# A change to a kernel

A Trainium2 kernel in Tile. Each change is traced through the code before it is run; then its result is given, and at the end why.

## The inputs

From the reference program:

~~~python
kernel_name = 'mk_conv_seq_d2_conv_nchw128_68a323'
~~~

The reference program's inputs, by name, type and shape:

~~~text
x: float32 [4, 128, 128, 128]
L0_conv_ln1_g: float32 [128]
L0_conv_ln1_b: float32 [128]
L0_conv_w_qkv: float32 [128, 384]
L0_conv_w_out: float32 [128, 128]
L0_conv_b_out: float32 [128]
L0_conv_ln2_g: float32 [128]
L0_conv_ln2_b: float32 [128]
L0_conv_w_p0: float32 [128, 256]
L0_conv_b_p0: float32 [256]
L0_conv_dw_k: float32 [256, 1, 5, 5]
L0_conv_bn_g: float32 [256]
L0_conv_bn_b: float32 [256]
L0_conv_w_p2: float32 [256, 128]
L0_conv_b_p2: float32 [128]
L1_conv_w1: float32 [128, 128, 3, 3]
L1_conv_w2: float32 [128, 128, 3, 3]
L1_conv_gamma1: float32 [128]
L1_conv_beta1: float32 [128]
L1_conv_gamma2: float32 [128]
L1_conv_beta2: float32 [128]
~~~

## The kernel

This version passes the check below. Parts that the changes do not touch are left out, as marked.

~~~python
from contextlib import ExitStack
import concourse.bass as bass
import concourse.tile as tile
from concourse import bass_isa, mybir
from concourse.masks import make_identity
from concourse._compat import with_exitstack
F32 = mybir.dt.float32
F8 = mybir.dt.float8e4
AF = mybir.ActivationFunctionType
ALU = mybir.AluOpType
AX = mybir.AxisListType
P = 128
HEADS = 4
HD = P // HEADS
RS = 16
STEP = RS - 2
NR = (P - RS) // STEP + 1
NT = RS * RS
RB = 4
NBLK = P // RB
QW = P + 2
LN_EPS = 1e-5
BN_EPS = 1e-5
ROUND = 12582912.0
N_TAPS = 25
MAX_SCORE = 64.0
NU = 2
UR = P // NU
GR = 16
CW = P // 2 + 2
NCK = 8
def row_chunks(start, stop, n=RB):
    return [(r, min(n, stop - r)) for r in range(start, stop, n)]
@with_exitstack
# ... lines 35 to 61 left out
):
    nc = tc.nc
    B = x.shape[0]
    PSUM = bass.MemoryType.PSUM
    tag = "s" if safe else "f"
    const = ctx.enter_context(tc.tile_pool(name=f"const_{tag}", bufs=1))
    dram = ctx.enter_context(
        tc.tile_pool(name=f"dram_{tag}", bufs=1, space=bass.MemoryType.DRAM)
    )
    xf_d = [dram.tile([P, P * P], F32, name=f"xf_d{b}") for b in range(B)]
    y2_d = [
        [dram.tile([UR + 4, 2, 2 * P, CW], F32, name=f"y2_d{b}{u}") for u in range(NU)]
        for b in range(B)
    ]
    cv_d = [dram.tile([P // GR, 2 * P, GR * P], F32, name=f"cv_d{b}") for b in range(B)]
    dw_d = dram.tile([NCK, P, 16 * 3 * 32], F32, name="dw_d")
    id_d = [dram.tile([P, P * P], F32, name=f"id_d{b}") for b in range(B)]
    def vector(v, name):
        n = v.shape[0] // P
        t = const.tile([P, n], F32, name=name)
        nc.sync.dma_start(out=t, in_=v.rearrange("(h p) -> p h", p=P))
        return t
    nc.scalar.preload_act_table_set("natural_log_exp_and_others")
    ident = const.tile([P, P], F32, name="ident")
    make_identity(nc, ident)
    avg = const.tile([P, P], F32, name="avg")
    nc.vector.memset(avg, 1.0 / P)
    center = const.tile([P, P], F32, name="center")
    nc.vector.tensor_scalar(center, ident, -1.0 / P, None, ALU.add)
    ones = const.tile([P, HD], F32, name="ones")
    nc.vector.memset(ones, 1.0)
    eps_t = const.tile([P, 1], F32, name="eps_t")
    nc.vector.memset(eps_t, LN_EPS)
    mhalf = const.tile([P, 2], F32, name="mhalf")
    nc.vector.memset(mhalf, -0.5)
    wqkv = const.tile([P, 3 * P], F32, name="wqkv")
    nc.sync.dma_start(out=wqkv, in_=w_qkv)
    g1, b1 = vector(ln1_g, "g1"), vector(ln1_b, "b1")
    wo = const.tile([P, P], F32, name="wo")
    nc.sync.dma_start(out=wo, in_=w_out)
    bo = vector(b_out, "bo")
    g2, b2 = vector(ln2_g, "g2"), vector(ln2_b, "b2")
    wp0 = const.tile([P, 2, P], F32, name="wp0")
    nc.sync.dma_start(out=wp0, in_=w_p0.rearrange("p (h m) -> p h m", h=2))
    bp0 = vector(b_p0, "bp0")
    bng, bnb = vector(bn_g, "bng"), vector(bn_b, "bnb")
    wp2 = const.tile([P, 2, P], F32, name="wp2")
    nc.sync.dma_start(out=wp2, in_=w_p2.rearrange("(h p) m -> p h m", p=P))
    bp2 = vector(b_p2, "bp2")
    ga1, be1 = vector(gamma1, "ga1"), vector(beta1, "be1")
    ga2, be2 = vector(gamma2, "ga2"), vector(beta2, "be2")
    with (
        tc.tile_pool(name=f"prep_{tag}", bufs=1) as prep,
        tc.tile_pool(name=f"ps_p_{tag}", bufs=1, space=PSUM) as ps_p,
    ):
        nc.vector.tensor_scalar(wqkv[:, :P], wqkv[:, :P], float(HD) ** -0.5, None, ALU.mult)
        pb = ps_p.tile([P, 8], F32, name="pb")
        qb = const.tile([P, 1], F32, name="qb")
        nc.tensor.matmul(pb[:, 0:1], wqkv[:, :P], b1, start=True, stop=True)
        nc.vector.tensor_copy(qb, pb[:, 0:1])
        bv = prep.tile([P, 1], F32, name="bv")
        nc.tensor.matmul(pb[:, 1:2], wqkv[:, 2 * P :], b1, start=True, stop=True)
        nc.vector.tensor_copy(bv, pb[:, 1:2])
        nc.tensor.matmul(pb[:, 2:3], wo, bv, start=True, stop=True)
        nc.vector.tensor_tensor(bo, pb[:, 2:3], bo, ALU.add)
        for h in range(2):
            nc.tensor.matmul(pb[:, 3 + h : 4 + h], wp0[:, h, :], b2, start=True, stop=True)
        nc.vector.tensor_tensor(bp0, pb[:, 3:5], bp0, ALU.add)
        nc.vector.tensor_scalar(wqkv, wqkv, g1, None, ALU.mult)
        nc.vector.tensor_scalar(wp0, wp0, g2, None, ALU.mult)
        if not safe:
            sq = prep.tile([P, 2 * P], F32, name="sq")
            nc.vector.tensor_tensor(sq, wqkv[:, : 2 * P], wqkv[:, : 2 * P], ALU.mult)
            all1 = prep.tile([P, P], F32, name="all1")
            nc.vector.memset(all1, 1.0)
            pn = ps_p.tile([P, 2 * P], F32, name="pn")
            nc.tensor.matmul(pn, all1, sq, start=True, stop=True)
            norm = prep.tile([P, 2 * HEADS], F32, name="norm")
            nc.vector.tensor_reduce(
                norm, pn.rearrange("p (h d) -> p h d", d=HD), AX.X, ALU.add
            )
            mask = prep.tile([P, HEADS], F32, name="mask")
            nc.vector.tensor_reduce(
                mask, ident.rearrange("p (h d) -> p h d", d=HD), AX.X, ALU.add
            )
            qb2 = prep.tile([P, 1], F32, name="qb2")
            nc.vector.tensor_tensor(qb2, qb, qb, ALU.mult)
            nc.vector.tensor_scalar(mask, mask, qb2, None, ALU.mult)
            pq = ps_p.tile([P, HEADS], F32, name="pq")
            nc.tensor.matmul(pq, all1, mask, start=True, stop=True)
            bound = prep.tile([P, HEADS], F32, name="bound")
            nc.vector.tensor_scalar(bound, norm[:, :HEADS], float(P), None, ALU.mult)
            nc.vector.tensor_tensor(bound, pq, bound, ALU.add)
            nc.vector.tensor_tensor(bound, bound, norm[:, HEADS:], ALU.mult)
            top = prep.tile([P, 1], F32, name="top")
            nc.vector.tensor_reduce(top, bound, AX.X, ALU.max)
            nc.vector.tensor_scalar(
                flag, top[0:1, :], MAX_SCORE**2 / (2.0 * P), None, ALU.is_ge
            )
    wq, kscale = [], []
    with tc.tile_pool(name=f"wprep_{tag}", bufs=2) as wprep:
        for n, w in enumerate((w1, w2)):
            wf = wprep.tile([P, 9 * P], F32, name="wf")
            nc.sync.dma_start(out=wf, in_=w)
            am = wprep.tile([P, 1], F32, name="am")
            nc.vector.tensor_reduce(am, wf, AX.X, ALU.max, apply_absolute_value=True)
            alpha = wprep.tile([P, 1], F32, name="alpha")
            nc.gpsimd.partition_all_reduce(alpha, am, P, bass_isa.ReduceOp.max)
            nc.vector.tensor_scalar(alpha, alpha, 1e-12, None, ALU.add)
            ks = const.tile([P, 1], F32, name=f"kscale{n}")
            nc.vector.tensor_scalar(ks, alpha, 1.0 / 105.0, None, ALU.mult)
            ra = wprep.tile([P, 1], F32, name="ra")
# ... lines 174 to 177 left out
            q = const.tile([P, 9, P], F8, name=f"wq{n}")
# ... lines 179 to 183 left out
    quad = const.tile([P, HEADS], F32, name="quad")
    nc.vector.tensor_reduce(quad, ident.rearrange("p (q d) -> p q d", d=32), AX.X, ALU.add)
    with (
        tc.tile_pool(name=f"dwp_{tag}", bufs=1) as dwp,
        tc.tile_pool(name=f"ps_w_{tag}", bufs=4, space=PSUM) as ps_w,
    ):
        zero = dwp.tile([P, 2 * 2 * 2 * CW], F32, name="zero")
# ... lines 191 to 196 left out
        dwk = dwp.tile([P, 2, N_TAPS], F32, name="dwk")
        nc.sync.dma_start(out=dwk, in_=dw_k.rearrange("(h p) o i j -> p h (o i j)", p=P))
        pk = ps_w.tile([P, 2 * P], F32, name="pw")
        for h in range(2):
            nc.tensor.transpose(pk[:N_TAPS, h * P : (h + 1) * P], dwk[:, h, :], ident)
        taps = dwp.tile([N_TAPS, 2 * P], F32, name="taps")
        nc.vector.tensor_copy(taps, pk[:N_TAPS])
        pick = dwp.tile([N_TAPS, 35, 7], F32, name="pick")
# ... lines 205 to 208 left out
        wst = dwp.tile([P, NCK, 16, 3, 32], F32, name="wst")
        ms = [dwp.tile([N_TAPS, 2, 32, 2], F32, name=f"m{n}") for n in range(4)]
        for m in ms:
            nc.gpsimd.memset(m, 0.0)
        for n in range(3 * 32):
            s, ro, eo = n // 32, n % 32 // 2, n % 2
            m = ms[n % 4]
            for half in range(2):
                nc.vector.tensor_copy(
                    m[:, half, : GR + 4, :],
                    pick[:, 15 - ro : 15 - ro + GR + 4, 2 * s - eo + 1 : 2 * s - eo + 3],
                )
            pw = ps_w.tile([P, 2 * P], F32, name="pw")
            nc.tensor.matmul(pw, m.rearrange("t a r e -> t (a r e)"), taps, start=True, stop=True)
            for half in range(2):
                hs = slice(64 * half, 64 * half + 64)
                o = wst[hs, :, :, s, 2 * ro + eo]
                i_ = pw[hs].rearrange("p (k a c) -> p k a c", k=NCK, a=2)[:, :, half, :]
                if half:
                    nc.scalar.copy(o, i_)
                else:
                    nc.vector.tensor_copy(o, i_)
        for k in range(NCK):
            nc.sync.dma_start(out=dw_d[k], in_=wst[:, k].rearrange("p c s m -> p (c s m)"))
    bands = [(b, i) for b in range(B) for i in range(NR)]
    units = [(b, u) for b in range(B) for u in range(NU)]
    st0 = const.tile([P, NCK, 2, 4, len(units), 6], F32, name="st0")
    with ExitStack() as actx:
        pool = lambda name, bufs, **k: actx.enter_context(
            tc.tile_pool(name=f"{name}_{tag}", bufs=bufs, **k)
        )
        xp, rp, yp, op = pool("xp", 3), pool("rp", 2), pool("yp", 2), pool("op", 2)
        y2p, up, cp = pool("y2p", 2), pool("up", 2), pool("cp", 2)
        work, att, attn_t = pool("work", 2), pool("att", 2 if safe else 3), pool("attn_t", 2 if safe else 3)
        small = pool("small", 6)
        ps_s, ps_o, ps_m = (pool(n, k, space=PSUM) for n, k in (("ps_s", 1), ("ps_o", 1), ("ps_m", 3)))
        xb, yr, qs, kr, ob = {}, {}, {}, {}, {}
        def normalise(src, n, dst):
            held = {}
            def head():
                pc = ps_m.tile([P, 512], F32, name="pm")
                nc.tensor.matmul(pc[:, :n], center, src(), start=True, stop=True)
                sq = work.tile([P, 512], F32, name="sq")
                nc.scalar.activation(sq[:, :n], pc[:, :n], AF.Square)
                held["pc"], held["sq"] = pc, sq
            def tail():
                pv = ps_m.tile([P, 512], F32, name="pm")
                nc.tensor.matmul(pv[:, :n], avg, held["sq"][:, :n], start=True, stop=True)
                rstd = work.tile([P, 512], F32, name="rstd")
                nc.scalar.activation(rstd[:, :n], pv[:, :n], AF.Ln, bias=eps_t)
                nc.scalar.activation(rstd[:, :n], rstd[:, :n], AF.Exp, scale=-0.5)
                nc.vector.tensor_tensor(dst(), held["pc"][:, :n], rstd[:, :n], ALU.mult)
            return [head, tail]
        def rows_of(t, r, n):
            return t[:, r : r + n, :].rearrange("p r c -> p (r c)")
        def windows(a, n):
            a = a[:, : n * P]
            return bass.AP(a.tensor, a.offset, [a.ap[0], [STEP, NR], [P, n], [1, RS]])
        def load_rows(pool, name, t, r, n):
            b, i = bands[t]
            xt = pool.tile([P, 512], F32, name=name)
            nc.sync.dma_start(
                out=xt[:, : n * P].rearrange("p (r c) -> p r c", c=P),
                in_=x[b, :, i * STEP + r : i * STEP + r + n, :],
            )
            return xt
        def row_blocks(t):
            return row_chunks(0 if bands[t][1] == 0 else 2, RS)
        def load_ahead(t, r):
            blocks = row_blocks(t)
            at = [r_ for r_, _ in blocks].index(r) + 2
            if at < len(blocks):
                xb[t, blocks[at][0]] = load_rows(xp, "xt", t, *blocks[at])
            elif t + 1 < len(bands):
                nxt = row_blocks(t + 1)[at - len(blocks)]
                xb[t + 1, nxt[0]] = load_rows(xp, "xt", t + 1, *nxt)
        def ln1_steps(t):
            b, i = bands[t]
            def begin():
                qs[t] = yp.tile([P, RS, P], F32, name="q")
                if i:
                    nc.gpsimd.tensor_copy(rows_of(qs[t], 0, 2), rows_of(qs[t - 1], RS - 2, 2))
                for held, name in ((yr, "yr"), (kr, "kr")):
                    held[t] = yp.tile([P, NR, RS, RS], F32, name=name)
                    if i:
                        nc.gpsimd.tensor_copy(
                            held[t][:, :, 0:2, :], held[t - 1][:, :, RS - 2 :, :]
                        )
            steps = [begin]
            for r, n in row_blocks(t):
                held = {}
                def xn(n=n, held=held):
                    held["xn"] = work.tile([P, 512], F32, name="xn")
                    return held["xn"][:, : n * P]
                steps += normalise(lambda r=r, n=n: xb.pop((t, r))[:, : n * P], n * P, xn)
                def project(r=r, n=n, held=held):
                    load_ahead(t, r)
                    xh = held["xn"]
                    nc.gpsimd.tensor_copy(yr[t][:, :, r : r + n, :], windows(xh, n))
                    for m in range(2):
                        pm = ps_m.tile([P, 512], F32, name="pm")
                        nc.tensor.matmul(
                            pm[:, : n * P], wqkv[:, m * P : (m + 1) * P], xh[:, : n * P],
                            start=True, stop=True,
                        )
                        if m:
                            nc.scalar.copy(kr[t][:, :, r : r + n, :], windows(pm, n))
                        else:
                            nc.scalar.activation(
                                rows_of(qs[t], r, n), pm[:, : n * P], AF.Identity, bias=qb
                            )
                steps.append(project)
            return steps
        def post_steps(t):
            b, i = bands[t]
            last = i == NR - 1
            rows = RS if last else STEP
            def begin():
                o = ob[t]
                if i:
                    nc.gpsimd.tensor_tensor(o[:, 0:2, :], o[:, 0:2, :], ob[t - 1][:, RS - 2 :, :], ALU.add)
                    nc.gpsimd.tensor_scalar(o[:, 0:2, :], o[:, 0:2, :], 0.5, 1.0, ALU.mult, ALU.mult)
                seam = o[:, :rows, STEP : STEP * NR].rearrange("p r (j c) -> p r j c", c=STEP)[:, :, :, 0:2]
                nc.gpsimd.tensor_scalar(seam, seam, 0.5, 1.0, ALU.mult, ALU.mult)
            steps = [begin]
            for r, n in row_chunks(0, rows):
                held = {}
                def project(r=r, n=n, held=held):
                    pm = ps_m.tile([P, 512], F32, name="pm")
                    nc.tensor.matmul(pm[:, : n * P], wo, rows_of(ob[t], r, n), start=True, stop=True)
                    xr = load_rows(rp, "xr", t, r, n)
                    xf = work.tile([P, 512], F32, name="xf")
                    nc.vector.scalar_tensor_tensor(
                        xf[:, : n * P], pm[:, : n * P], bo, xr[:, : n * P], ALU.add, ALU.add
                    )
                    nc.sync.dma_start(
                        out=xf_d[b][:, (i * STEP + r) * P : (i * STEP + r + n) * P], in_=xf[:, : n * P]
                    )
                    held["xf"] = xf
                def xn(n=n, held=held):
                    held["xn"] = work.tile([P, 512], F32, name="xn")
                    return held["xn"][:, : n * P]
                def p0(r=r, n=n, held=held):
                    row = i * STEP + r
                    for h in range(2):
                        pm = ps_m.tile([P, 512], F32, name="pm")
                        nc.tensor.matmul(
                            pm[:, : n * P], wp0[:, h, :], held["xn"][:, : n * P], start=True, stop=True
                        )
                        y = y2p.tile([P, RB, 2, CW], F32, name=f"y2_{h}")
                        nc.gpsimd.memset(y[:, :, :, 0:1], 0.0)
                        nc.gpsimd.memset(y[:, :, :, CW - 1 :], 0.0)
                        nc.scalar.activation(
                            y[:, :n, :, 1 : CW - 1],
                            pm[:, : n * P].rearrange("p (r c e) -> p r e c", r=n, e=2),
                            AF.Identity, bias=bp0[:, h : h + 1],
                        )
                        for u in range(NU):
                            a, z = max(row, u * UR - 2), min(row + n, (u + 1) * UR + 2)
                            if a < z:
                                nc.sync.dma_start(
                                    out=y2_d[b][u][
                                        a - u * UR + 2 : z - u * UR + 2, :, h * P : (h + 1) * P, :
                                    ].rearrange("r e p x -> p (r e) x"),
                                    in_=y[:, a - row : z - row].rearrange("p r e x -> p (r e) x"),
                                )
                steps.append(project)
                steps += normalise(lambda n=n, held=held: held["xf"][:, : n * P], n * P, xn)
                steps.append(p0)
            return steps
        def conv_steps(n):
            b, u = units[n]
            steps, U = [], {}
            def load(k):
                ut = up.tile([P, 4, 16, CW], F32, name="u")
                wt = up.tile([P, 16, 3, 32], F32, name="w")
                nc.sync.dma_start(out=wt.rearrange("p c s m -> p (c s m)"), in_=dw_d[k])
                for half in range(2):
                    ch = 32 * k + 16 * half
                    for a, z in ((0, GR), (GR, GR + 4)):
                        nc.sync.dma_start(
                            out=ut[64 * half + 2 * a : 64 * half + 2 * z].rearrange(
                                "p g c x -> p g (c x)"
                            ),
                            in_=bass.AP(
                                y2_d[b][u].tensor,
                                y2_d[b][u][a, 0, ch, 0:1].offset,
                                [[2 * P * CW, 2 * (z - a)], [GR * 2 * 2 * P * CW, 4], [1, 16 * CW]],
                            ),
                        )
                U[k] = ut, wt
            def pair(k, jj):
                ut, wt = U[k]
                pc = [ps_m.tile([P, 2, 256], F32, name="pm") for _ in range(2)]
                for j in range(2):
                    for s in range(3):
                        for half in range(2):
                            hs = slice(64 * half, 64 * half + 2 * GR + 8)
                            for q in range(4):
                                c = 8 * jj + 4 * j + q
                                nc.tensor.matmul(
                                    pc[half][32 * q : 32 * q + 32, j, :].rearrange(
                                        "p (g x) -> p g x", g=4
# ... lines 412 to 415 left out
                for half in range(2):
                    cv = cp.tile([P, 2, 4, 64], F32, name=f"c{half}")
# ... lines 418 to 431 left out
            for k in range(NCK):
                def one(k=k):
                    if k == 0:
                        load(0)
                    if k + 1 < NCK:
                        load(k + 1)
                    pair(k, 0)
                steps += [one, lambda k=k: pair(k, 1)]
            return steps
        def attention(t):
            b, i = bands[t]
            S = {}
            def begin():
                ob[t] = op.tile([P, RS, P], F32, name="ob")
            def queries(j, hs, r=0, n=RS):
                return qs[t][hs, r : r + n, j * STEP : j * STEP + RS]
            def region(src, j):
                return src[t][:, j].rearrange("p r c -> p (r c)")
            def values_in(j):
                pv = ps_m.tile([P, 2, P], F32, name="pm")
                for c in range(2):
                    nc.tensor.matmul(
                        pv[:, c, :], region(yr, j)[:, c * P : (c + 1) * P], wqkv[:, 2 * P :], start=True, stop=True
                    )
                v = attn_t.tile([P, 2, P], F32, name="v")
                nc.scalar.copy(v, pv)
                S["v", j] = v
            def scores(j):
                sc = [ps_s.tile([P, 2, 2, NT], F32, name=f"sc{p}") for p in range(2)]
                for kc in range(2):
                    for h in range(HEADS):
                        hs = slice(h * HD, (h + 1) * HD)
                        nc.tensor.matmul(
                            sc[h // 2][:, h % 2, kc, :].rearrange("p (r c) -> p r c", c=RS),
                            region(kr, j)[hs, kc * P : (kc + 1) * P], queries(j, hs),
                            start=True, stop=True,
                        )
                S["pt", j] = []
                for p in range(2):
                    pt = att.tile([P, 2, 2, NT], F32, name="pt")
                    nc.scalar.activation(pt, sc[p], AF.Exp)
                    S["pt", j].append(pt)
            def scores_safe(j):
                S["pt", j] = [att.tile([P, 2, 2, NT], F32, name="pt") for p in range(2)]
                qt = attn_t.tile([P, NT], F32, name="rd")
# ... lines 477 to 479 left out
                for h in range(HEADS):
                    hs = slice(h * HD, (h + 1) * HD)
                    sc = ps_s.tile([P, 2, 2, NT], F32, name=f"sc{h % 2}")
# ... lines 483 to 488 left out
                    nmax = small.tile([P, 2], F32, name="nmax")
                    nc.vector.tensor_reduce(nmax, sc[:, 0], AX.X, ALU.max, negate=True)
                    pr = attn_t.tile([P, 2, NT], F32, name="pr")
                    den = small.tile([P, 2], F32, name="den")
# ... lines 493 to 502 left out
                    for kc in range(2):
                        for c in range(2):
                            nc.tensor.transpose(
                                sc[:, 1, kc, c * P : (c + 1) * P], pr[:, c, kc * P : (kc + 1) * P], ident
                            )
                    nc.scalar.copy(S["pt", j][h // 2][:, h % 2], sc[:, 1])
            def values(j):
                pt, v = S.pop(("pt", j)), S.pop(("v", j))
                po = ps_o.tile([P, 2, NT], F32, name="po")
                for m in range(1 if safe else 2):
                    for kc in range(2):
                        for h in range(HEADS):
                            hs = slice(h * HD, (h + 1) * HD)
                            nc.tensor.matmul(
                                po[hs, m, :], ones if m else v[:, kc, hs], pt[h // 2][:, h % 2, kc, :],
                                start=(kc == 0), stop=(kc == 1),
                            )
                o, po_ = ob[t], po[:, 0, :].rearrange("p (r c) -> p r c", c=RS)
                new = o[:, :, j * STEP + 2 if j else 0 : j * STEP + RS]
                part = attn_t.tile([P, RS, 2], F32, name="part")
                if safe:
                    nc.vector.tensor_copy(new, po_[:, :, 2 if j else 0 :])
                    if j:
                        nc.vector.tensor_copy(part, po_[:, :, 0:2])
                else:
                    rd = attn_t.tile([P, NT], F32, name="rd")
                    nc.vector.reciprocal(rd, po[:, 1, :])
                    rd_ = rd.rearrange("p (r c) -> p r c", c=RS)
                    nc.vector.tensor_tensor(new, po_[:, :, 2 if j else 0 :], rd_[:, :, 2 if j else 0 :], ALU.mult)
                    if j:
                        nc.vector.tensor_tensor(part, po_[:, :, 0:2], rd_[:, :, 0:2], ALU.mult)
                if j:
                    seam = o[:, :, j * STEP : j * STEP + 2]
                    nc.gpsimd.tensor_tensor(seam, seam, part, ALU.add)
            steps = []
            for s in range(NR + 1):
                def one(s=s):
                    if s == 0:
                        begin()
                    if s < NR:
                        (scores_safe if safe else scores)(s)
                def two(s=s):
                    if s < NR:
                        values_in(s)
                    if s:
                        values(s - 1)
                steps += [one, two]
            return steps
        def interleave(main, *others):
            at = [0] * len(others)
            for n, step in enumerate(main):
                step()
                for m, other in enumerate(others):
                    upto = len(other) * (n + 1) // len(main)
                    for s in other[at[m] : upto]:
                        s()
                    at[m] = upto
        T = len(bands)
        todo, done = [], 0
        for n_, blk in enumerate(row_blocks(0)[:2]):
            xb[0, blk[0]] = load_rows(xp, "xt", 0, *blk)
        for s in ln1_steps(0):
            s()
        for t in range(T):
            side = post_steps(t - 1) if t >= 1 else []
            side += ln1_steps(t + 1) if t + 1 < T else []
            conv = []
            if t >= 2:
                b, i = bands[t - 2]
                if i == 4:
                    todo += conv_steps(2 * b)
                    share = -(-len(todo) // 4)
                elif i == NR - 1:
                    todo += conv_steps(2 * b + 1)
                    share = -(-len(todo) // 5)
                if todo:
                    conv, todo = todo[:share], todo[share:]
            interleave(attention(t), side, conv)
        interleave(post_steps(T - 1), todo)
        for s in conv_steps(len(units) - 1):
            s()
    def batchnorm(stats, n, gamma, beta, ks, name):
        mv = const.tile([P, n, 2], F32, name=f"mv{name}")
        for h in range(n):
            nc.vector.bn_aggr(mv[:, h, :], stats[h].rearrange("p c s -> p (c s)"))
        return affine(mv[:, :, 0], mv[:, :, 1], n, gamma, beta, ks, name)
    def affine(mean, var, n, gamma, beta, ks, name):
        rs = const.tile([P, n], F32, name=f"rs{name}")
        if ks is None:
            nc.vector.tensor_scalar(rs, var, BN_EPS, None, ALU.add)
        else:
            nc.vector.tensor_scalar(rs, var, ks, None, ALU.mult)
            nc.vector.tensor_scalar(rs, rs, ks, BN_EPS, ALU.mult, ALU.add)
        nc.gpsimd.tensor_tensor(rs, rs, mhalf[:, :n], ALU.pow)
        scale = const.tile([P, n], F32, name=f"scale{name}")
        nc.vector.tensor_tensor(scale, rs, gamma, ALU.mult)
        if ks is not None:
            nc.vector.tensor_scalar(scale, scale, ks, None, ALU.mult)
        shift = const.tile([P, n], F32, name=f"shift{name}")
        nc.vector.tensor_tensor(shift, mean, scale, ALU.mult)
        nc.vector.tensor_tensor(shift, beta, shift, ALU.subtract)
        return scale, shift
    mv0 = const.tile([P, 2, 2], F32, name="mv0")
    with (
        tc.tile_pool(name=f"bn0_{tag}", bufs=1) as bn0,
        tc.tile_pool(name=f"ps_q_{tag}", bufs=1, space=PSUM) as ps_q,
    ):
        nk = NCK * 2 * 4
        mv = bn0.tile([P, 2, nk], F32, name="mvp")
# ... lines 612 to 614 left out
        sq = bn0.tile([P, nk], F32, name="sqp")
        nc.vector.tensor_tensor(sq, mv[:, 0, :], mv[:, 0, :], ALU.mult)
        nc.vector.tensor_tensor(mv[:, 1, :], mv[:, 1, :], sq, ALU.add)
        all1 = bn0.tile([P, 1], F32, name="all1")
        nc.vector.memset(all1, 1.0 / 32)
        pq = ps_q.tile([P, 2, 2], F32, name="pq")
        for m in range(2):
            ex = bn0.tile([P, nk, 4], F32, name=f"ex{m}")
# ... lines 623 to 631 left out
        sq0 = bn0.tile([P, 2], F32, name="sq0")
# ... lines 633 to 635 left out
    st1 = const.tile([P, B * NBLK, 6], F32, name="st1")
    st2 = const.tile([P, B * NBLK, 6], F32, name="st2")
    q1p = ctx.enter_context(tc.tile_pool(name="q1p", bufs=1))
    ps_c = ctx.enter_context(tc.tile_pool(name="ps_c", bufs=4, space=PSUM))
    def padded(pool, name):
        q = pool.tile([P, QW, QW], F8, name=name)
        nc.gpsimd.memset(q[:, 0, :], 0.0)
        nc.gpsimd.memset(q[:, QW - 1, :], 0.0)
        nc.gpsimd.memset(q[:, 1 : QW - 1, 0:1], 0.0)
        nc.gpsimd.memset(q[:, 1 : QW - 1, QW - 1 :], 0.0)
        return q
    def conv3x3(q, w, k):
        pc = ps_c.tile([P, RB, P], F32, name="pc")
        for t in range(9):
            dy, dx = divmod(t, 3)
            nc.tensor.matmul(
                pc, w[:, t, :], q[:, k * RB + dy : k * RB + dy + RB, dx : dx + P],
                start=(t == 0), stop=(t == 8),
            )
        return pc
    def stats_of(st, n, pc):
        nc.vector.bn_stats(st[:, n, :], pc.rearrange("p r c -> p (r c)"))
    blocks = [(b, k) for b in range(B) for k in range(NBLK)]
    q1 = [padded(q1p, f"q1_{b}") for b in range(B)]
    with (
        tc.tile_pool(name="ld", bufs=3) as ld,
        tc.tile_pool(name="bw", bufs=2) as bw,
        tc.tile_pool(name="ps_b", bufs=2, space=PSUM) as ps_b,
    ):
        loaded = {}
        def load(n):
            b, k = blocks[n]
            px = slice(k * RB * P, (k + 1) * RB * P)
            cv = ld.tile([P, 2, RB * P], F32, name="cv")
# ... lines 670 to 675 left out
            xf = ld.tile([P, RB * P], F32, name="xfl")
            nc.sync.dma_start(out=xf, in_=xf_d[b][:, px])
            loaded[n] = cv, xf
        def first_stats(n):
            b, k = blocks[n]
            stats_of(st1, n, conv3x3(q1[b], wq[0], k))
        load(0)
        load(1)
        for n, (b, k) in enumerate(blocks):
# ... lines 685 to 687 left out
            ge = bw.tile([P, 2, RB * P], F32, name="ge")
# ... lines 689 to 695 left out
            pb = ps_b.tile([P, RB * P], F32, name="pb")
            for h in range(2):
                nc.tensor.matmul(pb, wp2[:, h, :], ge[:, h, :], start=(h == 0), stop=(h == 1))
            y = ld.tile([P, RB * P], F32, name="y")
            nc.vector.scalar_tensor_tensor(y, pb, bp2, xf, ALU.add, ALU.add)
            nc.sync.dma_start(out=id_d[b][:, k * RB * P : (k + 1) * RB * P], in_=y)
            a = bw.tile([P, RB * P], F32, name="a")
# ... lines 703 to 715 left out
    q2p = ctx.enter_context(tc.tile_pool(name="q2p", bufs=1))
    q2 = [padded(q2p, f"q2_{b}") for b in range(B)]
    ew = ctx.enter_context(tc.tile_pool(name="ew", bufs=3))
    for n, (b, k) in enumerate(blocks):
        pc = conv3x3(q1[b], wq[0], k)
        a = ew.tile([P, RB * P], F32, name="a")
# ... lines 722 to 733 left out
    def load_id(n):
        b, k = blocks[n]
        t = ew.tile([P, RB * P], F32, name="idt")
        nc.sync.dma_start(out=t, in_=id_d[b][:, k * RB * P : (k + 1) * RB * P])
        idt[n] = t
    load_id(0)
    load_id(1)
    for n, (b, k) in enumerate(blocks):
        if n + 2 < len(blocks):
            load_id(n + 2)
        pc = conv3x3(q2[b], wq[1], k)
        z = ew.tile([P, RB * P], F32, name="z")
# ... lines 746 to 750 left out
def conv_seq_kernel(tc: tile.TileContext, *args: bass.AP):
    nc = tc.nc
    with tc.tile_pool(name="flag", bufs=1) as fp:
        flag = fp.tile([1, 1], mybir.dt.int32, name="flag")
        layers(tc, False, flag, *args)
        large = nc.values_load(flag[0:1, 0:1])
        with tc.If(large > 0):
            layers(tc, True, flag, *args)
_INS = [
# ... lines 760 to 764 left out
def kernel(**inputs):
# ... lines 766 to 772 left out
    for name in _INS:
# ... lines 774 to 779 left out
        args.append(nc.dram_tensor(f"in_{name}_dram", a.shape, _mybir.dt.from_np(a.dtype), kind="ExternalInput").ap())
    args.append(nc.dram_tensor("out_0_dram", tuple(inputs["x"].shape), _mybir.dt.float32, kind="ExternalOutput").ap())
# ... lines 782 to 786 left out
~~~

## The check

Each version is built for the chip and then run in the instruction-level simulator with its race detector on. The run must end, and the outputs must be finite and agree with the reference within bounds. A version can fail by a data race, a semaphore race, a deadlock, NaN or inf, wrong values, a read of memory that it has not written, or a refusal by the build. The simulator fills memory that was never written with NaN and refuses most reads of bytes that still belong to an earlier tile. Tile gives a tile its slot at its first write; tiles of one tag take their slots in the order in which the code first writes them, while other ready work may be reordered; a deadlock over slots is found when the kernel is built.

## Change 1, to the kernel above

~~~diff
--- before.py
+++ after.py
@@ -129,6 +129,11 @@
         nc.vector.tensor_tensor(bp0, pb[:, 3:5], bp0, ALU.add)
         nc.vector.tensor_scalar(wqkv, wqkv, g1, None, ALU.mult)
         nc.vector.tensor_scalar(wp0, wp0, g2, None, ALU.mult)
+        for w in (wqkv, wp0.rearrange("p h m -> p (h m)")):
+            n = w.shape[1]
+            pw = ps_p.tile([P, 3 * P], F32, name="pw")
+            nc.tensor.matmul(pw[:, :n], center, w, start=True, stop=True)
+            nc.vector.tensor_copy(w, pw[:, :n])
         if not safe:
             sq = prep.tile([P, 2 * P], F32, name="sq")
             nc.vector.tensor_tensor(sq, wqkv[:, : 2 * P], wqkv[:, : 2 * P], ALU.mult)
@@ -237,28 +242,30 @@
         pool = lambda name, bufs, **k: actx.enter_context(
             tc.tile_pool(name=f"{name}_{tag}", bufs=bufs, **k)
         )
-        xp, rp, yp, op = pool("xp", 3), pool("rp", 2), pool("yp", 2), pool("op", 2)
+        xp, rp, yp, op = pool("xp", 4), pool("rp", 2), pool("yp", 2), pool("op", 2)
         y2p, up, cp = pool("y2p", 2), pool("up", 2), pool("cp", 2)
         work, att, attn_t = pool("work", 2), pool("att", 2 if safe else 3), pool("attn_t", 2 if safe else 3)
         small = pool("small", 6)
         ps_s, ps_o, ps_m = (pool(n, k, space=PSUM) for n, k in (("ps_s", 1), ("ps_o", 1), ("ps_m", 3)))
         xb, yr, qs, kr, ob = {}, {}, {}, {}, {}
-        def normalise(src, n, dst):
+        def normalise(src, n):
             held = {}
             def head():
                 pc = ps_m.tile([P, 512], F32, name="pm")
                 nc.tensor.matmul(pc[:, :n], center, src(), start=True, stop=True)
                 sq = work.tile([P, 512], F32, name="sq")
                 nc.scalar.activation(sq[:, :n], pc[:, :n], AF.Square)
-                held["pc"], held["sq"] = pc, sq
+                held["sq"] = sq
             def tail():
                 pv = ps_m.tile([P, 512], F32, name="pm")
                 nc.tensor.matmul(pv[:, :n], avg, held["sq"][:, :n], start=True, stop=True)
                 rstd = work.tile([P, 512], F32, name="rstd")
                 nc.scalar.activation(rstd[:, :n], pv[:, :n], AF.Ln, bias=eps_t)
                 nc.scalar.activation(rstd[:, :n], rstd[:, :n], AF.Exp, scale=-0.5)
-                nc.vector.tensor_tensor(dst(), held["pc"][:, :n], rstd[:, :n], ALU.mult)
-            return [head, tail]
+                xn = work.tile([P, 512], F32, name="xn")
+                nc.vector.tensor_tensor(xn[:, :n], src(), rstd[:, :n], ALU.mult)
+                return xn
+            return head, tail
         def rows_of(t, r, n):
             return t[:, r : r + n, :].rearrange("p r c -> p (r c)")
         def windows(a, n):
@@ -282,57 +289,59 @@
             elif t + 1 < len(bands):
                 nxt = row_blocks(t + 1)[at - len(blocks)]
                 xb[t + 1, nxt[0]] = load_rows(xp, "xt", t + 1, *nxt)
-        def ln1_steps(t):
+        def ln1_begin(t):
             b, i = bands[t]
-            def begin():
-                qs[t] = yp.tile([P, RS, P], F32, name="q")
+            qs[t] = yp.tile([P, RS, P], F32, name="q")
+            if i:
+                nc.gpsimd.tensor_copy(rows_of(qs[t], 0, 2), rows_of(qs[t - 1], RS - 2, 2))
+            for held, name in ((yr, "yr"), (kr, "kr")):
+                held[t] = yp.tile([P, NR, RS, RS], F32, name=name)
                 if i:
-                    nc.gpsimd.tensor_copy(rows_of(qs[t], 0, 2), rows_of(qs[t - 1], RS - 2, 2))
-                for held, name in ((yr, "yr"), (kr, "kr")):
-                    held[t] = yp.tile([P, NR, RS, RS], F32, name=name)
-                    if i:
-                        nc.gpsimd.tensor_copy(
-                            held[t][:, :, 0:2, :], held[t - 1][:, :, RS - 2 :, :]
-                        )
-            steps = [begin]
+                    nc.gpsimd.tensor_copy(
+                        held[t][:, :, 0:2, :], held[t - 1][:, :, RS - 2 :, :]
+                    )
+        def ln1_chunks(t):
+            chunks = []
             for r, n in row_blocks(t):
                 held = {}
-                def xn(n=n, held=held):
-                    held["xn"] = work.tile([P, 512], F32, name="xn")
-                    return held["xn"][:, : n * P]
-                steps += normalise(lambda r=r, n=n: xb.pop((t, r))[:, : n * P], n * P, xn)
-                def project(r=r, n=n, held=held):
+                head, tail = normalise(lambda r=r, n=n: xb[t, r][:, : n * P], n * P)
+                def first(r=r, head=head):
+                    head()
                     load_ahead(t, r)
-                    xh = held["xn"]
-                    nc.gpsimd.tensor_copy(yr[t][:, :, r : r + n, :], windows(xh, n))
-                    for m in range(2):
-                        pm = ps_m.tile([P, 512], F32, name="pm")
-                        nc.tensor.matmul(
-                            pm[:, : n * P], wqkv[:, m * P : (m + 1) * P], xh[:, : n * P],
-                            start=True, stop=True,
+                def second(r=r, n=n, held=held, tail=tail):
+                    held["xn"] = tail()
+                    nc.gpsimd.tensor_copy(yr[t][:, :, r : r + n, :], windows(held["xn"], n))
+                def project(m, r=r, n=n, held=held):
+                    pm = ps_m.tile([P, 512], F32, name="pm")
+                    nc.tensor.matmul(
+                        pm[:, : n * P], wqkv[:, m * P : (m + 1) * P], held["xn"][:, : n * P],
+                        start=True, stop=True,
+                    )
+                    if m:
+                        nc.scalar.copy(kr[t][:, :, r : r + n, :], windows(pm, n))
+                    else:
+                        nc.scalar.activation(
+                            rows_of(qs[t], r, n), pm[:, : n * P], AF.Identity, bias=qb
                         )
-                        if m:
-                            nc.scalar.copy(kr[t][:, :, r : r + n, :], windows(pm, n))
-                        else:
-                            nc.scalar.activation(
-                                rows_of(qs[t], r, n), pm[:, : n * P], AF.Identity, bias=qb
-                            )
-                steps.append(project)
-            return steps
-        def post_steps(t):
+                chunks.append(
+                    [first, second, lambda p=project: p(0), lambda p=project: p(1)]
+                )
+            return chunks
+        def post_begin(t):
             b, i = bands[t]
-            last = i == NR - 1
-            rows = RS if last else STEP
-            def begin():
-                o = ob[t]
-                if i:
-                    nc.gpsimd.tensor_tensor(o[:, 0:2, :], o[:, 0:2, :], ob[t - 1][:, RS - 2 :, :], ALU.add)
-                    nc.gpsimd.tensor_scalar(o[:, 0:2, :], o[:, 0:2, :], 0.5, 1.0, ALU.mult, ALU.mult)
-                seam = o[:, :rows, STEP : STEP * NR].rearrange("p r (j c) -> p r j c", c=STEP)[:, :, :, 0:2]
-                nc.gpsimd.tensor_scalar(seam, seam, 0.5, 1.0, ALU.mult, ALU.mult)
-            steps = [begin]
-            for r, n in row_chunks(0, rows):
+            rows = RS if i == NR - 1 else STEP
+            o = ob[t]
+            if i:
+                nc.gpsimd.tensor_tensor(o[:, 0:2, :], o[:, 0:2, :], ob[t - 1][:, RS - 2 :, :], ALU.add)
+                nc.gpsimd.tensor_scalar(o[:, 0:2, :], o[:, 0:2, :], 0.5, 1.0, ALU.mult, ALU.mult)
+            seam = o[:, :rows, STEP : STEP * NR].rearrange("p r (j c) -> p r j c", c=STEP)[:, :, :, 0:2]
+            nc.gpsimd.tensor_scalar(seam, seam, 0.5, 1.0, ALU.mult, ALU.mult)
+        def post_chunks(t):
+            b, i = bands[t]
+            chunks = []
+            for r, n in row_chunks(0, RS if i == NR - 1 else STEP):
                 held = {}
+                head, tail = normalise(lambda n=n, held=held: held["xf"][:, : n * P], n * P)
                 def project(r=r, n=n, held=held):
                     pm = ps_m.tile([P, 512], F32, name="pm")
                     nc.tensor.matmul(pm[:, : n * P], wo, rows_of(ob[t], r, n), start=True, stop=True)
@@ -345,37 +354,35 @@
                         out=xf_d[b][:, (i * STEP + r) * P : (i * STEP + r + n) * P], in_=xf[:, : n * P]
                     )
                     held["xf"] = xf
-                def xn(n=n, held=held):
-                    held["xn"] = work.tile([P, 512], F32, name="xn")
-                    return held["xn"][:, : n * P]
-                def p0(r=r, n=n, held=held):
+                def second(held=held, tail=tail):
+                    held["xn"] = tail()
+                def p0(h, r=r, n=n, held=held):
                     row = i * STEP + r
-                    for h in range(2):
-                        pm = ps_m.tile([P, 512], F32, name="pm")
-                        nc.tensor.matmul(
-                            pm[:, : n * P], wp0[:, h, :], held["xn"][:, : n * P], start=True, stop=True
-                        )
-                        y = y2p.tile([P, RB, 2, CW], F32, name=f"y2_{h}")
-                        nc.gpsimd.memset(y[:, :, :, 0:1], 0.0)
-                        nc.gpsimd.memset(y[:, :, :, CW - 1 :], 0.0)
-                        nc.scalar.activation(
-                            y[:, :n, :, 1 : CW - 1],
-                            pm[:, : n * P].rearrange("p (r c e) -> p r e c", r=n, e=2),
-                            AF.Identity, bias=bp0[:, h : h + 1],
-                        )
-                        for u in range(NU):
-                            a, z = max(row, u * UR - 2), min(row + n, (u + 1) * UR + 2)
-                            if a < z:
-                                nc.sync.dma_start(
-                                    out=y2_d[b][u][
-                                        a - u * UR + 2 : z - u * UR + 2, :, h * P : (h + 1) * P, :
-                                    ].rearrange("r e p x -> p (r e) x"),
-                                    in_=y[:, a - row : z - row].rearrange("p r e x -> p (r e) x"),
-                                )
-                steps.append(project)
-                steps += normalise(lambda n=n, held=held: held["xf"][:, : n * P], n * P, xn)
-                steps.append(p0)
-            return steps
+                    pm = ps_m.tile([P, 512], F32, name="pm")
+                    nc.tensor.matmul(
+                        pm[:, : n * P], wp0[:, h, :], held["xn"][:, : n * P], start=True, stop=True
+                    )
+                    y = y2p.tile([P, RB, 2, CW], F32, name=f"y2_{h}")
+                    nc.gpsimd.memset(y[:, :, :, 0:1], 0.0)
+                    nc.gpsimd.memset(y[:, :, :, CW - 1 :], 0.0)
+                    nc.scalar.activation(
+                        y[:, :n, :, 1 : CW - 1],
+                        pm[:, : n * P].rearrange("p (r c e) -> p r e c", r=n, e=2),
+                        AF.Identity, bias=bp0[:, h : h + 1],
+                    )
+                    for u in range(NU):
+                        a, z = max(row, u * UR - 2), min(row + n, (u + 1) * UR + 2)
+                        if a < z:
+                            nc.sync.dma_start(
+                                out=y2_d[b][u][
+                                    a - u * UR + 2 : z - u * UR + 2, :, h * P : (h + 1) * P, :
+                                ].rearrange("r e p x -> p (r e) x"),
+                                in_=y[:, a - row : z - row].rearrange("p r e x -> p (r e) x"),
+                            )
+                chunks.append(
+                    [project, head, second, lambda p=p0: p(0), lambda p=p0: p(1)]
+                )
+            return chunks
         def conv_steps(n):
             b, u = units[n]
             steps, U = [], {}
@@ -534,53 +541,74 @@
                 if j:
                     seam = o[:, :, j * STEP : j * STEP + 2]
                     nc.gpsimd.tensor_tensor(seam, seam, part, ALU.add)
-            steps = []
-            for s in range(NR + 1):
-                def one(s=s):
-                    if s == 0:
-                        begin()
-                    if s < NR:
-                        (scores_safe if safe else scores)(s)
-                def two(s=s):
-                    if s < NR:
-                        values_in(s)
-                    if s:
-                        values(s - 1)
-                steps += [one, two]
-            return steps
-        def interleave(main, *others):
-            at = [0] * len(others)
-            for n, step in enumerate(main):
-                step()
-                for m, other in enumerate(others):
-                    upto = len(other) * (n + 1) // len(main)
-                    for s in other[at[m] : upto]:
-                        s()
-                    at[m] = upto
-        T = len(bands)
-        todo, done = [], 0
-        for n_, blk in enumerate(row_blocks(0)[:2]):
-            xb[0, blk[0]] = load_rows(xp, "xt", 0, *blk)
-        for s in ln1_steps(0):
-            s()
-        for t in range(T):
-            side = post_steps(t - 1) if t >= 1 else []
-            side += ln1_steps(t + 1) if t + 1 < T else []
-            conv = []
+            begin()
+            return scores_safe if safe else scores, values_in, values
+        def beside(t):
+            one = ln1_chunks(t + 1) if t + 1 < T else []
+            two = post_chunks(t - 1) if t else []
             if t >= 2:
                 b, i = bands[t - 2]
                 if i == 4:
-                    todo += conv_steps(2 * b)
-                    share = -(-len(todo) // 4)
+                    todo.extend(conv_steps(2 * b))
+                    share[0] = -(-len(todo) // 4)
                 elif i == NR - 1:
-                    todo += conv_steps(2 * b + 1)
-                    share = -(-len(todo) // 5)
-                if todo:
-                    conv, todo = todo[:share], todo[share:]
-            interleave(attention(t), side, conv)
-        interleave(post_steps(T - 1), todo)
-        for s in conv_steps(len(units) - 1):
-            s()
+                    todo.extend(conv_steps(2 * b + 1))
+                    share[0] = -(-len(todo) // 5)
+            conv = [todo.pop(0) for _ in range(min(share[0], len(todo)))]
+            n = max(len(one), len(two), 1)
+            conv_of = [conv[len(conv) * c // (2 * n + 2) : len(conv) * (c + 1) // (2 * n + 2)] for c in range(2 * n + 2)]
+            steps = []
+            for c in range(n + 1):
+                first = one[c] if c < len(one) else [None] * 4
+                second = two[c] if c < len(two) else [None] * 5
+                before = two[c - 1] if 0 < c <= len(two) else [None] * 5
+                steps += [first[0]]
+                if c:
+                    steps += [second[0], before[3], *conv_of[2 * c], first[1], second[1], before[4]]
+                else:
+                    steps += [*conv_of[0], first[1], second[0]]
+                steps += [*conv_of[2 * c + 1]]
+                if c:
+                    steps += [second[2], first[2], first[3]]
+                else:
+                    steps += [first[2], second[1], first[3], second[2]]
+            return [s for s in steps if s]
+        T = len(bands)
+        todo, share = [], [0]
+        for n_, blk in enumerate(row_blocks(0)[:2]):
+            xb[0, blk[0]] = load_rows(xp, "xt", 0, *blk)
+        MANUAL = {mybir.EngineType.PE, mybir.EngineType.Activation, mybir.EngineType.DVE}
+        with tc.manual_schedule(engines=MANUAL):
+            ln1_begin(0)
+            for chunk in ln1_chunks(0):
+                for s in chunk:
+                    s()
+            last = None
+            for t in range(T):
+                scores, values_in, values = attention(t)
+                if t + 1 < T:
+                    ln1_begin(t + 1)
+                side, at = beside(t), 0
+                for j in range(NR):
+                    scores(j)
+                    if last:
+                        last()
+                    if j == 0 and t:
+                        post_begin(t - 1)
+                    for half in range(2):
+                        upto = len(side) * (2 * j + half + 1) // (2 * NR)
+                        for s in side[at:upto]:
+                            s()
+                        at = upto
+                        if half == 0:
+                            values_in(j)
+                    last = lambda j=j, values=values: values(j)
+            last()
+            post_begin(T - 1)
+            for s in beside(T):
+                s()
+            for s in todo + conv_steps(len(units) - 1):
+                s()
     def batchnorm(stats, n, gamma, beta, ks, name):
         mv = const.tile([P, n, 2], F32, name=f"mv{name}")
         for h in range(n):
~~~

### Trace

1. Hunks, in order.
   - Prep hunk: for `wqkv` (384 columns) and the flat view of `wp0` (256 columns), `pw` in `ps_p` takes `center` times the weights and is copied back in place.
   - Pools: `xp` goes from 3 to 4. `att` stays `2 if safe else 3`, `ps_s` 1, `ps_o` 1, `ps_m` 3.
   - `normalise`: `pc` is no longer held, `tail` multiplies `src()` by `rstd` and allocates `xn` itself.
   - `ln1_steps` becomes `ln1_begin` and `ln1_chunks`. `xb` is indexed, not popped, and `load_ahead` moves to the head step.
   - `post_steps` becomes `post_begin` and `post_chunks`, with `p0(h)` split in two.
   - `attention` now runs `begin()` and returns three functions. `beside(t)` weaves the LN1, post and conv steps.
   - The driver is rewritten under `tc.manual_schedule(engines=MANUAL)` for PE, Activation and DVE.

2. Prep arithmetic. `center` is I - 1/P, symmetric, so `matmul(pw, center, w)` gives center·w. The old product was (gW)ᵀ·center·x·rstd, and the new one is (center·gW)ᵀ·x·rstd, which is equal. The V columns are centred too, and `yr` now holds x·rstd, so they match. `qb`, `bv` and the `bp0` bias are computed earlier from the raw weights, so they are unchanged. The bound on the scores then uses norms of centred weights against centred vectors of the same length, which is still valid.

3. Prep space and legality. `pw` is 384·4 = 1536 bytes, one bank. With `pb`, `pn` and `pq` that makes 4 of 8 banks. The matmul writes PSUM in fp32, and VectorE reads PSUM and writes SBUF. The copy overwrites `w` after the matmul has read it, a dependency Tile tracks. Nothing is wrong here.

4. `xb` lifetime. Chunk c's head loads c+2, and its tail reads c again. At most c, c+1 and c+2 are live, against 4 slots. The initial two loads cover chunks 0 and 1, and the last two heads of a band load the first two blocks of band t+1. Every key is written before it is read.

5. `pm` lifetime. Is any `pm` held across steps now? `head` ends with Square, `tail` with Ln on `pv`, each LN1 `project` and `p0(h)` with its ScalarE read, the post `project` with its VectorE read, `values_in` with its copy. `pair` takes two, and their matmuls and the start of the evacuation loop are in one step (its inner lines are partly left out). Dropping `held["pc"]` removes the only tile printed as held over steps, so three slots suffice.

6. `xn`, `sq`, `xf` in `beside`. NR = (128-16)//14+1 = 9, and every band has 4 chunks on each side.
   - Trip c=0: LN tail writes xn A, both LN projects read it, then post tail writes xn B.
   - c=1: `before[3]` reads B, LN tail writes into A (free), `before[4]` reads B last, then post tail takes B, and the LN projects read A.
   - c=4: only `before[3]` and `before[4]` remain.
   - Two `xn` live at most, against 2 slots. `sq` has one live at a time, and `xf` moves on after its tail and store.

7. Conv readiness. `conv_steps(2*b)` is added when `bands[t-2]` has i = 4. Post of t-2 ran in `beside(t-1)` and wrote rows up to 70, while unit 0 needs rows below 66. The second unit is added at i = 8, also after its post steps. The last unit runs after `beside(T)`. The order holds.

8. `post_begin(t-1)` runs after `last()` at j = 0, so after `values(8)` of band t-1 in the code. The sources of `ob`, including the last seam, are therefore written before it.

9. Attention slots, fast pass. `scores(j)` comes before `last()`, which is `values(j-1)`. Four `pt` tiles are then wanted with 3 slots. ScalarE's second Exp of j waits for `pt(j-1, 0)`. On PE the score matmuls of j need `sc0` and `sc1`, freed by the Exps of j-1, so PE passes them and reaches `values(j-1)`, whose inputs are all earlier. That frees the slot and Exp proceeds. With order fixed per engine, this pass moves on.

10. Attention slots, safe pass. `conv_seq_kernel` also traces `layers(tc, True, ...)` inside `tc.If`, so it must be scheduled whatever the flag. There `att` has 2 slots, and `scores_safe(j)` first writes each `pt` with `nc.scalar.copy(S["pt", j][h // 2][:, h % 2], sc[:, 1])`. Take j = 1:
    - `pt(0,0)` and `pt(0,1)` fill both slots. Their last readers are the matmuls of `values(0)`, called after the whole of `scores(1)`.
    - h = 0: matmuls into `sc0`, softmax, transposes into `sc[:, 1]`, then the ScalarE copy to `pt(1,0)`. It needs the slot of `pt(0,0)`, so it waits for `values(0)` on PE.
    - h = 1 uses `sc1`.
    - h = 2: `name=f"sc{h % 2}"` is `sc0` again, with `ps_s` bufs 1. Its PE matmuls wait for the release of h = 0's `sc0`, whose last reader is that waiting ScalarE copy.
    - `values(0)` stands on PE behind the matmuls of h = 2.

    Could PE run `values(0)` ahead? The earlier version had the same code order (`one` then `two`), but no manual schedule, so ready `values(0)` work could be taken first. Now PE, ScalarE and VectorE are named in `MANUAL`, and the `with` covers the safe pass too. PE h=2 waits for the ScalarE copy, the copy waits for `values(0)`, and `values(0)` waits behind PE h=2.

11. Can the left-out lines of `scores_safe` break that cycle? They lie between the score matmuls and the transposes. The `sc` tag, the copy, the `pt` list and the pool size are all printed. None of the missing lines can place `values(0)`, which the driver calls from `last()`. The cycle stands.

12. Weighing. Arithmetic, `pm`, `xn`, `xb` and conv ordering close, and the fast pass can progress. The safe pass has a slot cycle at its first band, j = 1, on every schedule that honours the fixed engine order. The forecast is that scheduling stops with a deadlock over slots `pt` and `sc0`, found at build before any value is computed. The remaining doubt is how strictly the manual schedule keeps order.

Verdict before the run: it deadlocks (chance of passing: 8 in 100).

### Result

The version deadlocked.

~~~text
DeadlockException: Deadlock detected!
Tile y2_0_42460 (needed by I-42461, InstMemset from kernel.py::366) is waiting for a slot of tag 'y2_0' (without tag= or offset=, a tile's tag is its name) of pool 'y2p_s' (bufs=2); all of that tag's slots are held by y2_0_41991, y2_0_42228.
Tile y2_1_42569 (needed by I-42570, InstMemset from kernel.py::366) is waiting for a slot of tag 'y2_1' (without tag= or offset=, a tile's tag is its name) of pool 'y2p_s' (bufs=2); all of that tag's slots are held by y2_1_42100, y2_1_42332.
Tile xr_42216 (needed by I-42217, InstDMACopy from kernel.py::277) is waiting for a slot of tag 'xr' (without tag= or offset=, a tile's tag is its name) of pool 'rp_s' (bufs=2); all of that tag's slots are held by xr_41781, xr_41984.
Tile w_47847 (needed by I-47848, InstDMACopy from kernel.py::392) is waiting for a slot of tag 'w' (without tag= or offset=, a tile's tag is its name) of pool 'up_s' (bufs=2); all of that tag's slots are held by w_47131, w_47138.
Tile xt_41356 (needed by I-41357, InstDMACopy from kernel.py::277) is waiting for a slot of tag 'xt' (without tag= or offset=, a tile's tag is its name) of pool 'xp_s' (bufs=4); all of that tag's slots are held by xt_40749, xt_40769, xt_40873, xt_41071.
Tile pt_40875 (needed by I-40895, InstTensorCopy from kernel.py::515) is waiting for a slot of tag 'pt' (without tag= or offset=, a tile's tag is its name) of pool 'att_s' (bufs=2); all of that tag's slots are held by pt_40792, pt_40793.
If the tiles on a line above must be live at the same time, raise bufs= for their tag or give some of them another tag.
  line 810, in kernel: with _tile.TileContext(nc) as tc:
~~~

## Trying a fix

Step 10 found it: `pt_40875` is refused while `pt_40792` and `pt_40793` hold both `att_s` slots. The message does not list `sc0`. The safe pass must issue `values(j-1)` before `scores_safe(j)`; unlike more `att` slots, that reordering takes no SBUF.

~~~diff
--- before.py
+++ after.py
@@ -591,6 +591,8 @@
                 side, at = beside(t), 0
                 for j in range(NR):
+                    if safe and last:
+                        last()
                     scores(j)
-                    if last:
+                    if last and not safe:
                         last()
                     if j == 0 and t:
~~~

Both `pt` slots now have their last readers on PE ahead of the first copy in `scores_safe(j)`, so `sc0` is released for h = 2. `values(8)` of a band still precedes its `post_begin`, and `ob` keeps two slots. The fast order is unchanged, and no tile is added. The `y2_0`, `y2_1`, `xr`, `w` and `xt` waits should clear with it. The remaining risk is a numeric or slot fault in left-out lines, hidden until now. Chance of passing: 87 in 100.

The patched version passed the check.

The run confirms that the patched version builds and agrees with the reference; it was not run on a chip. The safe pass stands under `tc.If(large > 0)` and the value of `flag` is not printed, so the run shows that this pass builds, but not whether it was executed. The patch cures the fault and keeps the manual schedule in both passes; the safe pass gives up issuing a region's scores ahead of the previous region's values. "The safe pass must issue `values(j-1)` before `scores_safe(j)`" is too strong: a place between heads, before work that waits, would also free the slots.

## Why change 1 failed

With a fixed engine order, a slot's last reader must not stand behind work that waits for that slot, directly or through another engine. The rule follows from the code and from Tile's slots. Before the change, the safe pass had the same `att` and `ps_s` sizes and also wrote scores before values, but its order was free, so ready `values(0)` matmuls could go ahead.

On a chip. The build stops while the instructions are being ordered, so no program exists and nothing reaches a chip.

The trace in hindsight. The forecast was right, and step 10 decided it. The message confirms the `pt` half but lists no wait for `sc0`; that half is read from the code. If the left-out lines compute `pr` on ScalarE, PE stops sooner, at the transposes of h = 1, because that work stands behind the waiting copy; `values(0)` stands behind either place. The patched version, which moves only the safe pass's values ahead of the next scores, passes with the manual schedule kept.

Step 7 is false in "wrote rows up to 70". For i = 4 the post chunks cover rows 4·14 = 56 to 56+14-1 = 69. Unit 0 stores rows below 64+2 = 66, so its conclusion stands.

Step 9, on the fast pass, agrees with the patched version, whose fast order is unchanged. Step 11 is false in "They lie between the score matmuls and the transposes": lines 477 to 479 stand before the loop over h, and the score matmuls themselves are not printed, so they are among the left-out lines. Its conclusion, that none of these lines can place `values(0)`, stands. The trace named no second fault, and the patched run showed none.

To carry over. When a change fixes engine order over code that has several variants, check each variant: for every tag, count the slots wanted before the last reader of the oldest tile is issued, and see whether that reader stands on its engine behind work that waits for the slot, directly or through another engine.
